# Expert routing table: pre-filled DRAM rows, full-width routed rows, and token ids read directly per block

A Trainium2 kernel in Tile, reviewed for correctness before it was run.

## The reference

~~~python
import numpy as np
import jax
import jax.numpy as jnp
def _softmax(x, axis=-1):
    return jax.nn.softmax(x, axis=axis)
def _gelu(x):
    return jax.nn.gelu(x, approximate=True)
def _silu(x):
    return jax.nn.silu(x)
def _sigmoid(x):
    return jax.nn.sigmoid(x)
def _layernorm(x, axis=-1, eps=1e-05):
    m = jnp.mean(x, axis=axis, keepdims=True)
    v = jnp.var(x, axis=axis, keepdims=True)
    return (x - m) / jnp.sqrt(v + eps)
def _scatter_add(tgt, idx, src, axis=0):
    return tgt.at[idx].add(src)
def _segment_sum(src, seg, n):
    return jax.ops.segment_sum(src, seg, n)
kernel_name = 'mk_adaln_d1_jaxref_r4_f38356'
def setup_inputs(seed: int=0):
    np.random.seed(seed)
    _w = jnp.asarray
    def _L0_attn_setup():
        import jax, jax.numpy as jnp
        import numpy as np
        HEADS = 16
        DIM_HEAD = 64
        SCALE = DIM_HEAD ** (-0.5)
        key = jax.random.key(seed)
        k1, k2, k3 = jax.random.split(key, 3)
        B, N, D = (4, 1024, 256)
        inner = HEADS * DIM_HEAD
        x = jax.random.normal(k1, (B, N, D), dtype=jnp.float32)
        w_qkv = jax.random.normal(k2, (D, 3 * inner), dtype=jnp.float32) * D ** (-0.5)
        w_out = jax.random.normal(k3, (inner, D), dtype=jnp.float32) * inner ** (-0.5)
        b_out = jnp.zeros((D,), dtype=jnp.float32)
        return {'x': x, 'w_qkv': w_qkv, 'w_out': w_out, 'b_out': b_out}
    _L0_attn_in = _L0_attn_setup()
    def _L0_ffn_setup():
        import jax, jax.numpy as jnp
        import numpy as np
        B, S, F, E, K = (4, 256, 256, 8, 2)
        H = 4 * F
        key = jax.random.key(seed)
        ks = jax.random.split(key, 7)
        def xavier(k, shape):
            fan_in, fan_out = (shape[-2], shape[-1])
            scale = jnp.sqrt(6.0 / (fan_in + fan_out))
            return jax.random.uniform(k, shape, jnp.float32, -scale, scale)
        return {'x': jax.random.normal(ks[0], (B, S, F), jnp.float32), 'Wg': xavier(ks[1], (F, E)), 'bg': jnp.zeros((E,), jnp.float32), 'W1': xavier(ks[2], (E, F, H)), 'b1': jnp.zeros((E, H), jnp.float32), 'W2': xavier(ks[3], (E, H, F)), 'b2': jnp.zeros((E, F), jnp.float32)}
    _L0_ffn_in = _L0_ffn_setup()
    _L0_c = _w((lambda *s: np.random.randn(*s).astype(np.float32) * 0.05)(1, 256))
    _L0_wmod = _w((lambda *s: np.random.randn(*s).astype(np.float32) * 0.05)(256, 6 * 256) * 256 ** (-0.5))
    _d = {'L0_attn_x': _L0_attn_in['x'], 'L0_attn_w_qkv': _L0_attn_in['w_qkv'], 'L0_attn_w_out': _L0_attn_in['w_out'], 'L0_attn_b_out': _L0_attn_in['b_out'], 'L0_ffn_Wg': _L0_ffn_in['Wg'], 'L0_ffn_bg': _L0_ffn_in['bg'], 'L0_ffn_W1': _L0_ffn_in['W1'], 'L0_ffn_b1': _L0_ffn_in['b1'], 'L0_ffn_W2': _L0_ffn_in['W2'], 'L0_ffn_b2': _L0_ffn_in['b2'], 'L0_c': _L0_c, 'L0_wmod': _L0_wmod}
    _x0 = _d['L0_attn_x']
    _d['L0_attn_x'] = jax.random.normal(jax.random.fold_in(jax.random.key(seed), 1), (1, 4096, 256), dtype=_x0.dtype)
    del _x0
    return _d
def reference(L0_attn_x, L0_attn_w_qkv, L0_attn_w_out, L0_attn_b_out, L0_ffn_Wg, L0_ffn_bg, L0_ffn_W1, L0_ffn_b1, L0_ffn_W2, L0_ffn_b2, L0_c, L0_wmod):
    def _L0_attn_ref(x, w_qkv, w_out, b_out):
        import jax, jax.numpy as jnp
        import numpy as np
        HEADS = 16
        DIM_HEAD = 64
        SCALE = DIM_HEAD ** (-0.5)
        B, N, D = x.shape
        inner = HEADS * DIM_HEAD
        qkv = x @ w_qkv
        q, k, v = jnp.split(qkv, 3, axis=-1)
        def to_heads(t):
            return t.reshape(B, N, HEADS, DIM_HEAD).transpose(0, 2, 1, 3)
        q, k, v = (to_heads(q), to_heads(k), to_heads(v))
        q = jax.nn.softmax(q * SCALE, axis=-1)
        k = jax.nn.softmax(k, axis=-2)
        context = jnp.einsum('bhnd,bhne->bhde', q, k)
        out = jnp.einsum('bhde,bhnd->bhne', context, v)
        out = out.transpose(0, 2, 1, 3).reshape(B, N, inner)
        return out @ w_out + b_out
    def _L0_ffn_ref(x, Wg, bg, W1, b1, W2, b2):
        import jax, jax.numpy as jnp
        import numpy as np
        B, S, F, E, K = (4, 256, 256, 8, 2)
        H = 4 * F
        gate_probs = jax.nn.softmax(x @ Wg + bg, axis=-1)
        k = K
        _, top_idx = jax.lax.top_k(gate_probs, k)
        expert_mask = jax.nn.one_hot(top_idx, gate_probs.shape[-1], dtype=gate_probs.dtype).sum(-2)
        selected = gate_probs * expert_mask
        selected = selected / (selected.sum(-1, keepdims=True) + 1e-08)
        h = jax.nn.gelu(jnp.einsum('bsf,efh->bseh', x, W1) + b1)
        expert_out = jnp.einsum('bseh,ehf->bsef', h, W2) + b2[None, None]
        return jnp.einsum('bsef,bse->bsf', expert_out, selected)
    x = L0_attn_x
    mod = (_silu(L0_c) @ L0_wmod).reshape(L0_c.shape[0], 6, 1, -1)
    sa, ca, ga, sb, cb, gb = (mod[:, 0], mod[:, 1], mod[:, 2], mod[:, 3], mod[:, 4], mod[:, 5])
    ga = (2 * (ga >= 0) - 1) * jnp.maximum(jnp.abs(ga), 0.25)
    gb = (2 * (gb >= 0) - 1) * jnp.maximum(jnp.abs(gb), 0.25)
    h = _layernorm(x, axis=-1) * (1 + ca) + sa
    x = x + ga * _L0_attn_ref(h, L0_attn_w_qkv, L0_attn_w_out, L0_attn_b_out)
    h = _layernorm(x, axis=-1) * (1 + cb) + sb
    x = x + gb * _L0_ffn_ref(h, L0_ffn_Wg, L0_ffn_bg, L0_ffn_W1, L0_ffn_b1, L0_ffn_W2, L0_ffn_b2)
    return x
_drawn_inputs = setup_inputs
def setup_inputs(seed=0):
    import zlib
    import numpy as np
    out = dict(_drawn_inputs(seed))
    spreads = {'L0_attn_b_out': (0.0, 0.32),
     'L0_ffn_bg': (0.0, 0.504),
     'L0_ffn_b1': (0.0, 0.512),
     'L0_ffn_b2': (0.0, 0.417)}
    factors = {}
    for name, (base, spread) in spreads.items():
        noise = np.random.default_rng([zlib.crc32(name.encode()), seed]).standard_normal(out[name].shape)
        drawn = base * np.exp(spread * noise) if base else spread * noise
        out[name] = jnp.asarray(drawn.astype(out[name].dtype))
    for name, factor in factors.items():
        out[name] = (out[name] * factor).astype(out[name].dtype)
    return out
~~~

## The kernel before

This version read memory that it had not written, or went out of bounds:

~~~text
RuntimeError: Attempt to read data for sbuf tensor row_2354 (id: 274) accessed memory that's potentially conflicting with
  - wqk_138 (line 135, id: 40)
~~~

~~~python
from contextlib import ExitStack
import concourse.bass as bass
import concourse.tile as tile
from concourse import mybir
from concourse.masks import make_identity
from concourse._compat import with_exitstack
from concourse.ap import dram_disjoint_views
from concourse.bass import IndirectOffsetOnAxis, ds
FP = mybir.dt.float32
I32 = mybir.dt.int32
ENG = mybir.EngineType
AF = mybir.ActivationFunctionType
ALU = mybir.AluOpType
AX = mybir.AxisListType
P = 128
EPS = 1e-5
HEADS = 16
DH = 64
TPC = 4
BLK = 256
BT = BLK // P
@with_exitstack
def adaln_block_kernel(
    ctx: ExitStack,
    tc: tile.TileContext,
    x: bass.AP,
    w_qkv: bass.AP,
    w_out: bass.AP,
    b_out: bass.AP,
    wg: bass.AP,
    bg: bass.AP,
    w1: bass.AP,
    b1: bass.AP,
    w2: bass.AP,
    b2: bass.AP,
    c: bass.AP,
    wmod: bass.AP,
    out: bass.AP,
):
    nc = tc.nc
    _, N, D = x.shape
    INNER = HEADS * DH
    E, _, H = w1.shape
    KB = D // P
    HB = H // P
    PAIRS = HEADS // 2
    CH = TPC * P
    NCH = N // CH
    NT = N // P
    CT = 2
    PPB = 3
    CW = P + 1
    SCALE = DH ** (-0.5)
    NB = 2 * N // BLK + E - 1
    ROW = D + E + 8
    NOWHERE = 1 << 20
    xv = x[0].rearrange("(c p t) d -> c p t d", p=P, t=TPC)
    ov = out[0].rearrange("(c p t) d -> c p t d", p=P, t=TPC)
    const = ctx.enter_context(tc.tile_pool(name="const", bufs=1))
    small = ctx.enter_context(tc.tile_pool(name="small", bufs=4))
    ps_a = ctx.enter_context(tc.tile_pool(name="ps_a", bufs=5, space=bass.MemoryType.PSUM))
    ps_b = ctx.enter_context(tc.tile_pool(name="ps_b", bufs=3, space=bass.MemoryType.PSUM))
    ident = const.tile([P, P], FP, tag="ident", name="ident")
    make_identity(nc, ident)
    ones = const.tile([P, P], FP, tag="ones", name="ones")
    nc.gpsimd.memset(ones, 1.0)
    rank = const.tile([P, 1, E], FP, tag="rank", name="rank")
    for e in range(E):
        nc.gpsimd.memset(rank[:, :, e : e + 1], float(E - e))
    xs = [const.tile([P, TPC, D], FP, tag=f"x{i}", name=f"x{i}") for i in range(NCH)]
    hT = [const.tile([P, KB, CH], FP, tag=f"hT{i}", name=f"hT{i}") for i in range(NCH)]
    mv = const.tile([P, NT, 2], FP, tag="mv", name="mv")
    rstd = const.tile([P, NT], FP, tag="rstd", name="rstd")
    mod_sb = const.tile([P, 4, KB], FP, tag="mod_sb", name="mod_sb")
    ga_bc = const.tile([P, D], FP, tag="ga_bc", name="ga_bc")
    gb_bc = const.tile([P, D], FP, tag="gb_bc", name="gb_bc")
    gab = const.tile([1, D], FP, tag="gab", name="gab")
    b2g = const.tile([E, D], FP, tag="b2g", name="b2g")
    b1T = const.tile([P, E * HB], FP, tag="b1T", name="b1T")
    wg_sb = const.tile([P, KB, E], FP, tag="wg_sb", name="wg_sb")
    bg_bc = const.tile([P, 1, E], FP, tag="bg_bc", name="bg_bc")
    routed = tc.dram_tile([E * N, ROW], FP, name="routed")
    b1_d = tc.dram_tile([E, P, HB], FP, name="b1_d")
    b2_d = tc.dram_tile([E, D], FP, name="b2_d")
    before = const.tile([P, P], FP, tag="before", name="before")
    nc.gpsimd.memset(before, 1.0)
    nc.gpsimd.affine_select(
        before, before, pattern=[[1, P]], compare_op=ALU.is_gt, fill=0.0, base=0, channel_multiplier=-1
    )
    token = const.tile([P, NCH, TPC], I32, tag="token", name="token")
    nc.gpsimd.iota(token, pattern=[[CH, NCH], [1, TPC]], base=0, channel_multiplier=TPC)
    ints = const.tile([P, NB + BT + E], I32, tag="ints", name="ints")
    nc.gpsimd.iota(ints[:, :NB], pattern=[[1, NB]], base=0, channel_multiplier=0)
    nc.gpsimd.iota(ints[:, NB : NB + BT], pattern=[[P, BT]], base=0, channel_multiplier=1)
    nc.gpsimd.iota(ints[:, NB + BT :], pattern=[[1, E]], base=0, channel_multiplier=0)
    nums = const.tile([P, NB + BT + E], FP, tag="nums", name="nums")
    nc.vector.tensor_copy(nums, ints)
    blk_no, slot_no, exp_no = nums[:, :NB], nums[:, NB : NB + BT], nums[:, NB + BT :]
    region = const.tile([P, 1, E], FP, tag="region", name="region")
    nc.vector.tensor_scalar(region[:, 0, :], exp_no, float(N), None, ALU.mult)
    for i in range(NCH):
        nc.sync.dma_start(xs[i], xv[i])
    def transpose_chunk(src, i: int, col_scale: int, col_shift: int):
        for kb in range(KB):
            pt = ps_b.tile([P, CH], FP, tag="b", name="pt")
            for t in range(TPC):
                nc.tensor.transpose(
                    pt[:, t * P : (t + 1) * P], src[:, t, kb * P : (kb + 1) * P], ident
                )
            nc.scalar.activation(
                hT[i][:, kb, :],
                pt,
                AF.Identity,
                bias=mod_sb[:, col_shift, kb : kb + 1],
                scale=mod_sb[:, col_scale, kb : kb + 1],
            )
    def stats(i: int, t: int):
        st = small.tile([P, 6], FP, tag="st", name="st")
        nc.vector.bn_stats(st, xs[i][:, t, :])
        nc.vector.bn_aggr(mv[:, i * TPC + t, :], st)
    def finish_stats():
        nc.vector.tensor_scalar(rstd, mv[:, :, 1], EPS, None, ALU.add)
        nc.scalar.activation(rstd, rstd, AF.Sqrt)
        nc.vector.reciprocal(rstd, rstd)
    def normalise(pool, i: int):
        xn = pool.tile([P, TPC, D], FP, tag="xn", name="xn")
        for t in range(TPC):
            n = i * TPC + t
            nc.vector.tensor_scalar(
                xn[:, t, :], xs[i][:, t, :], mv[:, n, 0:1], rstd[:, n : n + 1],
                ALU.subtract, ALU.mult,
            )
        return xn
    with tc.tile_pool(name="attn", bufs=1) as attn:
        wqk = attn.tile([P, KB, 2 * INNER], FP, tag="wqk", name="wqk")
        wvT = attn.tile([P, PAIRS, D], FP, tag="wvT", name="wvT")
        wo = attn.tile([P, PAIRS, D], FP, tag="wo", name="wo")
        weff = attn.tile([P, KB, D], FP, tag="weff", name="weff")
        ctx_acc = attn.tile([P, PAIRS, CW], FP, tag="ctx_acc", name="ctx_acc")
        with tc.tile_pool(name="setup", bufs=1) as setup:
            c_row = setup.tile([KB, P], FP, tag="c_row", name="c_row")
            wm = setup.tile([P, KB, 6 * D], FP, tag="wm", name="wm")
            wv = setup.tile([P, KB, INNER], FP, tag="wv", name="wv")
            b1_rows = setup.tile([E * HB, P], FP, tag="b1_rows", name="b1_rows")
            bo_row = setup.tile([1, D], FP, tag="bo_row", name="bo_row")
            b2_rows = setup.tile([E, D], FP, tag="b2_rows", name="b2_rows")
            qkv_v = w_qkv.rearrange("(kb p) f -> p kb f", p=P)
            nc.scalar.dma_start(c_row, c[0].rearrange("(kb p) -> kb p", p=P))
            nc.scalar.dma_start(wm, wmod.rearrange("(kb p) f -> p kb f", p=P))
            nc.scalar.dma_start(wqk[:, :, INNER:], qkv_v[:, :, INNER : 2 * INNER])
            nc.scalar.dma_start(wqk[:, :, :INNER], qkv_v[:, :, :INNER])
            nc.scalar.dma_start(wv, qkv_v[:, :, 2 * INNER :])
            nc.gpsimd.dma_start(bo_row, b_out.rearrange("(o f) -> o f", o=1))
            nc.gpsimd.dma_start(b1_rows, b1.rearrange("e (hb p) -> (e hb) p", p=P))
            nc.gpsimd.dma_start(b2_rows, b2)
            nc.gpsimd.dma_start(wg_sb, wg.rearrange("(kb p) e -> p kb e", p=P))
            nc.gpsimd.dma_start(bg_bc, bg.rearrange("(o e) -> o e", o=1).partition_broadcast(P))
            nc.gpsimd.dma_start(wo, w_out.rearrange("(q p) f -> p q f", p=P))
            pc = ps_a.tile([P, KB], FP, tag="a", name="pc")
            nc.tensor.transpose(pc, c_row, ident[:KB, :KB])
            cT = setup.tile([P, KB], FP, tag="cT", name="cT")
            nc.vector.tensor_copy(cT, pc)
            sig = setup.tile([P, KB], FP, tag="sig", name="sig")
            nc.scalar.activation(sig, cT, AF.Exp, scale=-1.0)
            nc.vector.tensor_scalar(sig, sig, 1.0, None, ALU.add)
            nc.vector.reciprocal(sig, sig)
            sc = setup.tile([P, KB], FP, tag="sc", name="sc")
            nc.vector.tensor_tensor(sc, cT, sig, ALU.mult)
            sc_bc = setup.tile([P, KB, P], FP, tag="sc_bc", name="sc_bc")
            for kb in range(KB):
                nc.vector.tensor_scalar(sc_bc[:, kb, :], ones, sc[:, kb : kb + 1], None, ALU.mult)
            pm = ps_a.tile([P, 4, KB], FP, tag="a", name="pm")
            for j, m in enumerate((0, 1, 3, 4)):
                for fb in range(KB):
                    for kb in range(KB):
                        nc.tensor.matmul(
                            pm[:, j, fb : fb + 1],
                            wm[:, kb, m * D + fb * P : m * D + (fb + 1) * P],
                            sc[:, kb : kb + 1],
                            start=(kb == 0),
                            stop=(kb == KB - 1),
                        )
            nc.vector.tensor_copy(mod_sb, pm)
            for j in (1, 3):
                nc.vector.tensor_scalar(mod_sb[:, j, :], mod_sb[:, j, :], 1.0, None, ALU.add)
            for m, g_bc in ((2, ga_bc), (5, gb_bc)):
                pg = ps_a.tile([P, D], FP, tag="a", name="pg")
                for kb in range(KB):
                    nc.tensor.matmul(
                        pg,
                        sc_bc[:, kb, :],
                        wm[:, kb, m * D : (m + 1) * D],
                        start=(kb == 0),
                        stop=(kb == KB - 1),
                    )
                g = setup.tile([P, D], FP, tag=f"g{m}", name=f"g{m}")
                nc.vector.tensor_copy(g, pg)
                mag = setup.tile([P, D], FP, tag=f"mag{m}", name=f"mag{m}")
                nc.vector.tensor_scalar(mag, g, -1.0, None, ALU.mult)
                nc.vector.tensor_tensor(mag, mag, g, ALU.max)
                nc.vector.tensor_scalar(mag, mag, 0.25, None, ALU.max)
                nc.vector.tensor_scalar(g, g, 0.0, 2.0, ALU.is_ge, ALU.mult)
                nc.vector.tensor_scalar(g, g, -1.0, None, ALU.add)
                nc.vector.tensor_tensor(g_bc, g, mag, ALU.mult)
            nc.vector.tensor_tensor(gab, bo_row, ga_bc[0:1, :], ALU.mult)
            nc.vector.tensor_tensor(b2g, b2_rows, gb_bc[0:E, :], ALU.mult)
            pb = ps_a.tile([P, E * HB], FP, tag="a", name="pb")
            nc.tensor.transpose(pb, b1_rows, ident[: E * HB, : E * HB])
            nc.vector.tensor_copy(b1T, pb)
            nc.sync.dma_start(
                b1_d.rearrange("e p h -> p e h"), b1T.rearrange("p (e h) -> p e h", e=E)
            )
            nc.sync.dma_start(b2_d, b2g)
            for q in range(0, PAIRS, 2):
                pv = ps_a.tile([P, 2, D], FP, tag="a", name="pv")
                for j in range(2):
                    for kb in range(KB):
                        nc.tensor.transpose(
                            pv[:, j, kb * P : (kb + 1) * P],
                            wv[:, kb, (q + j) * P : (q + j + 1) * P],
                            ident,
                        )
                nc.vector.tensor_copy(wvT[:, q : q + 2, :], pv)
        kmax = attn.tile([P, PAIRS, NCH], FP, tag="kmax", name="kmax")
        nkmax = attn.tile([P, PAIRS], FP, tag="nkmax", name="nkmax")
        nk_bc = attn.tile([P, INNER], FP, tag="nk_bc", name="nk_bc")
        for i in range(NCH):
            for t in range(TPC):
                stats(i, t)
        finish_stats()
        with tc.tile_pool(name="ln1", bufs=2) as ln1:
            for i in range(NCH):
                transpose_chunk(normalise(ln1, i), i, 1, 0)
                for q in range(PAIRS):
                    pk = ps_a.tile([P, CH], FP, tag="a", name="pkT")
                    for kb in range(KB):
                        nc.tensor.matmul(
                            pk,
                            wqk[:, kb, INNER + q * P : INNER + (q + 1) * P],
                            hT[i][:, kb, :],
                            start=(kb == 0),
                            stop=(kb == KB - 1),
                        )
                    nc.vector.tensor_reduce(kmax[:, q, i : i + 1], pk, AX.X, ALU.max)
            nc.vector.tensor_reduce(nkmax, kmax, AX.X, ALU.max, negate=True)
            for half in range(2):
                pn = ps_a.tile([P, 4, P], FP, tag="a", name="pn")
                for j in range(4):
                    q = half * 4 + j
                    diag = ln1.tile([P, P], FP, tag="diag", name="diag")
                    nc.vector.tensor_scalar(diag, ident, nkmax[:, q : q + 1], None, ALU.mult)
                    nc.tensor.matmul(pn[:, j, :], ones, diag, start=True, stop=True)
                nc.vector.tensor_copy(
                    nk_bc[:, half * 512 : (half + 1) * 512], pn.rearrange("p j n -> p (j n)")
                )
        with tc.tile_pool(name="qk", bufs=2 * CT) as qkp:
            for n0 in range(0, NT, CT):
                tiles = []
                for n in range(n0, n0 + CT):
                    i, t = divmod(n, TPC)
                    h_t = hT[i][:, :, t * P : (t + 1) * P]
                    qs = qkp.tile([P, PAIRS, CW], FP, tag="qs", name="qs")
                    ek = qkp.tile([P, INNER], FP, tag="ek", name="ek")
                    nc.gpsimd.memset(qs[:, :, P : P + 1], 1.0)
                    qv = qs[:, :, :P].rearrange("p q (h d) -> p q h d", d=DH)
                    qmax = small.tile([P, PAIRS, 2, 1], FP, tag="qmax", name="qmax")
                    qsum = small.tile([P, PAIRS, 2, 1], FP, tag="qsum", name="qsum")
                    for half in range(2):
                        pq = ps_a.tile([P, 4, 2, DH], FP, tag="a", name="pq")
                        for kb in range(KB):
                            nc.tensor.matmul(
                                pq.rearrange("p q h d -> p (q h d)"),
                                h_t[:, kb, :],
                                wqk[:, kb, half * 512 : (half + 1) * 512],
                                start=(kb == 0),
                                stop=(kb == KB - 1),
                            )
                        qh = slice(half * 4, half * 4 + 4)
                        nc.vector.tensor_reduce(qmax[:, qh, :, :], pq, AX.X, ALU.max)
                        nc.vector.tensor_tensor(
                            qv[:, qh, :, :],
                            pq,
                            qmax[:, qh, :, :].to_broadcast([P, 4, 2, DH]),
                            ALU.subtract,
                        )
                    nc.scalar.activation(qs[:, :, :P], qs[:, :, :P], AF.Exp, scale=SCALE)
                    for half in range(2):
                        pk = ps_a.tile([P, 512], FP, tag="a", name="pk")
                        for kb in range(KB):
                            nc.tensor.matmul(
                                pk,
                                h_t[:, kb, :],
                                wqk[:, kb, INNER + half * 512 : INNER + (half + 1) * 512],
                                start=(kb == 0),
                                stop=(kb == KB - 1),
                            )
                        cols = slice(half * 512, (half + 1) * 512)
                        nc.vector.tensor_tensor(ek[:, cols], pk, nk_bc[:, cols], ALU.add)
                    nc.scalar.activation(ek, ek, AF.Exp)
                    nc.vector.tensor_reduce(qsum, qv, AX.X, ALU.add)
                    nc.vector.reciprocal(qsum, qsum)
                    nc.gpsimd.tensor_tensor(
                        qv, qv, qsum.to_broadcast([P, PAIRS, 2, DH]), ALU.mult
                    )
                    tiles.append((qs, ek))
                for q0 in range(0, PAIRS, PPB):
                    nq = min(PPB, PAIRS - q0)
                    pctx = ps_b.tile([P, PPB, CW], FP, tag="b", name="pctx")
                    for j in range(nq):
                        q = q0 + j
                        for k, (qs, ek) in enumerate(tiles):
                            nc.tensor.matmul(
                                pctx[:, j, :],
                                ek[:, q * P : (q + 1) * P],
                                qs[:, q, :],
                                start=(k == 0),
                                stop=(k == CT - 1),
                            )
                    acc = ctx_acc[:, q0 : q0 + nq, :]
                    if n0 == 0:
                        nc.vector.tensor_copy(acc, pctx[:, :nq, :])
                    else:
                        nc.vector.tensor_tensor(acc, acc, pctx[:, :nq, :], ALU.add)
        with tc.tile_pool(name="fold", bufs=1) as fold:
            zr = fold.tile([P, PAIRS, 1], FP, tag="zr", name="zr")
            ctxn = fold.tile([P, PAIRS, P], FP, tag="ctxn", name="ctxn")
            m_sb = fold.tile([P, PAIRS, D], FP, tag="m_sb", name="m_sb")
            nc.vector.reciprocal(zr, ctx_acc[:, :, P : P + 1])
            nc.gpsimd.memset(ctxn, 0.0)
            for hh in range(2):
                r = slice(hh * DH, (hh + 1) * DH)
                nc.vector.tensor_tensor(
                    ctxn[r, :, r], ctx_acc[r, :, r], zr[r].to_broadcast([DH, PAIRS, DH]), ALU.mult
                )
            for q in range(0, PAIRS, 2):
                pm2 = ps_a.tile([P, 2, D], FP, tag="a", name="pm2")
                for j in range(2):
                    nc.tensor.matmul(
                        pm2[:, j, :], ctxn[:, q + j, :], wo[:, q + j, :], start=True, stop=True
                    )
                nc.vector.tensor_copy(m_sb[:, q : q + 2, :], pm2)
            for kb in range(KB):
                pw = ps_a.tile([P, D], FP, tag="a", name="pw")
                for q in range(PAIRS):
                    nc.tensor.matmul(
                        pw,
                        wvT[:, q, kb * P : (kb + 1) * P],
                        m_sb[:, q, :],
                        start=(q == 0),
                        stop=(q == PAIRS - 1),
                    )
                nc.vector.tensor_tensor(weff[:, kb, :], pw, ga_bc, ALU.mult)
        for i in range(NCH):
            for t in range(TPC):
                po = ps_a.tile([P, D], FP, tag="a", name="po")
                for kb in range(KB):
                    nc.tensor.matmul(
                        po,
                        hT[i][:, kb, t * P : (t + 1) * P],
                        weff[:, kb, :],
                        start=(kb == 0),
                        stop=False,
                    )
                nc.tensor.matmul(po, ones[0:1, :], gab, start=False, stop=True)
                nc.vector.tensor_tensor(xs[i][:, t, :], xs[i][:, t, :], po, ALU.add)
                stats(i, t)
            nc.sync.dma_start(ov[i], xs[i])
        finish_stats()
    gate = ctx.enter_context(tc.tile_pool(name="gate", bufs=2))
    table = ctx.enter_context(tc.tile_pool(name="table", bufs=1))
    lists = dram_disjoint_views(routed, 2 * NT)
    seen = table.tile([P, E], FP, tag="seen", name="seen")
    nc.vector.memset(seen, 0.0)
    full = [P, TPC, E]
    def per_token(name):
        return gate.tile([P, TPC, 1], FP, tag=name, name=name)
    def per_expert(name):
        return gate.tile(full, FP, tag=name, name=name)
    def first_greatest(hot, src, name):
        best = per_token(f"{name}_best")
        nc.vector.tensor_reduce(best, src, AX.X, ALU.max)
        nc.vector.tensor_tensor(hot, src, best.to_broadcast(full), ALU.is_equal)
        nc.vector.tensor_tensor(hot, hot, rank.to_broadcast(full), ALU.mult)
        nc.vector.tensor_reduce(best, hot, AX.X, ALU.max)
        nc.vector.tensor_tensor(hot, hot, best.to_broadcast(full), ALU.is_equal)
    for i in range(NCH):
        row = gate.tile([P, TPC, ROW], FP, tag="row", name="row")
        for t in range(TPC):
            n = i * TPC + t
            nc.vector.tensor_scalar(
                row[:, t, :D], xs[i][:, t, :], mv[:, n, 0:1], rstd[:, n : n + 1],
                ALU.subtract, ALU.mult,
            )
        transpose_chunk(row, i, 3, 2)
        pl = ps_b.tile(full, FP, tag="b", name="pl")
        for t in range(TPC):
            for kb in range(KB):
                nc.tensor.matmul(
                    pl[:, t, :],
                    hT[i][:, kb, t * P : (t + 1) * P],
                    wg_sb[:, kb, :],
                    start=(kb == 0),
                    stop=(kb == KB - 1),
                )
        prob = per_expert("prob")
        nc.vector.tensor_tensor(prob, pl, bg_bc.to_broadcast(full), ALU.add)
        top = per_token("top")
        nc.vector.tensor_reduce(top, prob, AX.X, ALU.max)
        nc.vector.tensor_tensor(prob, prob, top.to_broadcast(full), ALU.subtract)
        nc.scalar.activation(prob, prob, AF.Exp)
        tot = per_token("tot")
        nc.vector.tensor_reduce(tot, prob, AX.X, ALU.add)
        nc.vector.reciprocal(tot, tot)
        nc.vector.tensor_tensor(prob, prob, tot.to_broadcast(full), ALU.mult)
        hots = gate.tile([P, 2, TPC, E], FP, tag="hots", name="hots")
        first_greatest(hots[:, 0], prob, "hot1")
        rest = per_expert("rest")
        nc.vector.scalar_tensor_tensor(rest, hots[:, 0], -4.0, prob, ALU.mult, ALU.add)
        first_greatest(hots[:, 1], rest, "hot2")
        both = per_expert("both")
        nc.vector.tensor_tensor(both, hots[:, 0], hots[:, 1], ALU.add)
        sel = row[:, :, D : D + E]
        nc.vector.tensor_tensor(sel, prob, both, ALU.mult)
        nc.vector.tensor_reduce(tot, sel, AX.X, ALU.add)
        nc.vector.tensor_scalar(tot, tot, 1e-8, None, ALU.add)
        nc.vector.reciprocal(tot, tot)
        nc.vector.tensor_tensor(sel, sel, tot.to_broadcast(full), ALU.mult)
        nc.vector.tensor_copy(row[:, :, D + E : D + E + 1].bitcast(I32), token[:, i, :].unsqueeze(2))
        upto = per_expert("upto")
        for t in range(TPC):
            nc.vector.tensor_copy(upto[:, t, :], seen)
            nc.vector.tensor_tensor(seen, seen, both[:, t, :], ALU.add)
        pp = ps_b.tile(full, FP, tag="b", name="pp")
        flat = "p t e -> p (t e)"
        nc.tensor.matmul(
            pp.rearrange(flat), before, both.rearrange(flat), start=True, stop=False
        )
        nc.tensor.matmul(pp.rearrange(flat), ones, upto.rearrange(flat), start=False, stop=True)
        place = per_expert("place")
        nc.vector.tensor_tensor(place, pp, region.to_broadcast(full), ALU.add)
        dest = gate.tile([P, 2, TPC, 1], FP, tag="dest", name="dest")
        for k in range(2):
            nc.vector.tensor_tensor(hots[:, k], hots[:, k], place, ALU.mult)
        nc.vector.tensor_reduce(dest, hots, AX.X, ALU.add)
        dest_i = gate.tile([P, 2, TPC], I32, tag="dest_i", name="dest_i")
        nc.vector.tensor_copy(dest_i, dest[:, :, :, 0])
        for t in range(TPC):
            for k in range(2):
                nc.gpsimd.indirect_dma_start(
                    lists[(i * TPC + t) * 2 + k],
                    IndirectOffsetOnAxis(ap=dest_i[:, k, t : t + 1], axis=0),
                    row[:, t, :],
                    None,
                )
    pn = ps_b.tile([P, E], FP, tag="b", name="pcnt")
    nc.tensor.matmul(pn, ones, seen, start=True, stop=True)
    cnt = table.tile([P, 1, E], FP, tag="cnt", name="cnt")
    nc.vector.tensor_copy(cnt[:, 0, :], pn)
    cnt_i = table.tile([P, E], I32, tag="cnt_i", name="cnt_i")
    nc.vector.tensor_scalar(cnt[:, 0, :], cnt[:, 0, :], float(BLK - 1), None, ALU.add)
    nc.vector.tensor_copy(cnt_i, cnt[:, 0, :])
    nc.vector.tensor_scalar(cnt[:, 0, :], cnt[:, 0, :], float(BLK - 1), None, ALU.subtract)
    nc.vector.tensor_scalar(
        cnt_i, cnt_i, BLK.bit_length() - 1, None, ALU.arith_shift_right
    )
    ends = table.tile([P, 1, E], FP, tag="ends", name="ends")
    starts = table.tile([P, 1, E], FP, tag="starts", name="starts")
    nblk = table.tile([P, E], FP, tag="nblk", name="nblk")
    nc.vector.tensor_copy(nblk, cnt_i)
    nc.vector.tensor_copy(ends[:, 0, :], nblk)
    for e in range(1, E):
        nc.vector.tensor_tensor(
            ends[:, 0, e : e + 1], ends[:, 0, e : e + 1], ends[:, 0, e - 1 : e], ALU.add
        )
    nc.vector.tensor_tensor(starts[:, 0, :], ends[:, 0, :], nblk, ALU.subtract)
    wide = [P, NB, E]
    def wide_tile(name):
        return table.tile(wide, FP, tag=name, name=name)
    jb = blk_no.unsqueeze(2).to_broadcast(wide)
    mine = wide_tile("mine")
    off = wide_tile("off")
    tmp = wide_tile("tmp")
    nc.vector.tensor_tensor(mine, jb, starts.to_broadcast(wide), ALU.is_ge)
    nc.vector.tensor_tensor(tmp, jb, ends.to_broadcast(wide), ALU.is_lt)
    nc.vector.tensor_tensor(mine, mine, tmp, ALU.mult)
    nc.vector.tensor_tensor(off, jb, starts.to_broadcast(wide), ALU.subtract)
    nc.vector.tensor_scalar(off, off, float(BLK), None, ALU.mult)
    info = table.tile([P, 3, NB], FP, tag="info", name="info")
    nc.vector.tensor_tensor(tmp, off, region.to_broadcast(wide), ALU.add)
    nc.vector.tensor_tensor(tmp, tmp, mine, ALU.mult)
    nc.vector.tensor_reduce(info[:, 0, :], tmp, AX.X, ALU.add)
    nc.vector.tensor_tensor(tmp, mine, exp_no.unsqueeze(1).to_broadcast(wide), ALU.mult)
    nc.vector.tensor_reduce(info[:, 1, :], tmp, AX.X, ALU.add)
    nc.vector.tensor_tensor(tmp, cnt.to_broadcast(wide), off, ALU.subtract)
    nc.vector.tensor_tensor(tmp, tmp, mine, ALU.mult)
    nc.vector.tensor_reduce(info[:, 2, :], tmp, AX.X, ALU.add)
    where = table.tile([P, 2, NB], I32, tag="where", name="where")
    nc.vector.tensor_copy(where, info[:, 0:2, :])
    wpool = ctx.enter_context(tc.tile_pool(name="experts", bufs=2))
    bpool = ctx.enter_context(tc.tile_pool(name="block", bufs=2))
    rows_out = out[0]
    w1_v = w1.rearrange("e (kb p) h -> e p kb h", p=P)
    w2_v = w2.rearrange("e (hb p) f -> e p hb f", p=P)
    IN_RANGE = "the table holds rows and experts that exist"
    def load(b: int):
        first = nc.values_load(
            where[0:1, 0, b : b + 1], engines=[ENG.SP], min_val=0, max_val=E * N - BLK,
            skip_runtime_bounds_check_because=IN_RANGE,
        )
        e = nc.values_load(
            where[0:1, 1, b : b + 1], engines=[ENG.SP], min_val=0, max_val=E - 1,
            skip_runtime_bounds_check_because=IN_RANGE,
        )
        xg = bpool.tile([P, BT, ROW], FP, tag="xg", name="xg")
        nc.sync.dma_start(xg, routed[ds(first, BLK), :].rearrange("(j p) w -> p j w", p=P))
        w1_sb = wpool.tile([P, KB, H], FP, tag="w1", name="w1_sb")
        nc.sync.dma_start(w1_sb, w1_v[ds(e, 1)].squeeze(0))
        b1_sb = bpool.tile([P, HB], FP, tag="b1", name="b1_sb")
        nc.sync.dma_start(b1_sb, b1_d[ds(e, 1)].squeeze(0))
        w2_sb = wpool.tile([P, HB, D], FP, tag="w2", name="w2_sb")
        nc.sync.dma_start(w2_sb, w2_v[ds(e, 1)].squeeze(0))
        b2_sb = bpool.tile([P, D], FP, tag="b2", name="b2_sb")
        nc.sync.dma_start(b2_sb, b2_d[ds(e, 1)].squeeze(0).partition_broadcast(P))
        return xg, w1_sb, b1_sb, w2_sb, b2_sb
    def prepare(b: int, xg, w1_sb, b1_sb, w2_sb, b2_sb):
        xT = bpool.tile([P, KB, BLK], FP, tag="xT", name="xT")
        for kb in range(KB):
            pt = ps_b.tile([P, BLK], FP, tag="b", name="ptb")
            for j in range(BT):
                nc.tensor.transpose(
                    pt[:, j * P : (j + 1) * P], xg[:, j, kb * P : (kb + 1) * P], ident
                )
            nc.scalar.activation(
                xT[:, kb, :], pt, AF.Identity,
                bias=mod_sb[:, 2, kb : kb + 1], scale=mod_sb[:, 3, kb : kb + 1],
            )
        held = bpool.tile([P, BT], I32, tag="held", name="held")
        nc.vector.tensor_scalar(held, slot_no, info[:, 2, b : b + 1], None, ALU.is_lt)
        who = bpool.tile([P, BT], I32, tag="who", name="who")
        nc.vector.memset(who, NOWHERE)
        nc.vector.copy_predicated(who, held, xg[:, :, D + E].bitcast(I32))
        g = bpool.tile([P, BT, E], FP, tag="g", name="g")
        nc.vector.tensor_tensor(
            g, xg[:, :, D : D + E], mine[:, b : b + 1, :].to_broadcast([P, BT, E]), ALU.mult
        )
        gs = bpool.tile([P, BT], FP, tag="gs", name="gs")
        nc.vector.tensor_reduce(gs, g, AX.X, ALU.add)
        return xT, who, gs
    def hidden(xT, b1_sb, w1_sb):
        gl = bpool.tile([P, HB, BLK], FP, tag="gl", name="gl")
        for hb in range(HB):
            ph = ps_a.tile([P, BLK], FP, tag="a", name="ph")
            for kb in range(KB):
                nc.tensor.matmul(
                    ph,
                    w1_sb[:, kb, hb * P : (hb + 1) * P],
                    xT[:, kb, :],
                    start=(kb == 0),
                    stop=(kb == KB - 1),
                )
            nc.scalar.activation(
                gl[:, hb, :], ph, AF.Gelu_apprx_tanh, bias=b1_sb[:, hb : hb + 1]
            )
        return gl
    def project(gl, w2_sb, b2_sb, who, gs):
        acc = bpool.tile([P, BT, D], FP, tag="acc", name="acc")
        for j in range(BT):
            nc.gpsimd.indirect_dma_start(
                acc[:, j, :], None, rows_out, IndirectOffsetOnAxis(ap=who[:, j : j + 1], axis=0),
                bounds_check=N - 1, oob_is_err=False,
            )
        for j in range(BT):
            nc.vector.scalar_tensor_tensor(
                acc[:, j, :], b2_sb, gs[:, j : j + 1], acc[:, j, :], ALU.mult, ALU.add
            )
        sent = []
        for j in range(BT):
            py = ps_b.tile([P, D], FP, tag="b", name="py")
            for hb in range(HB):
                nc.tensor.matmul(
                    py,
                    gl[:, hb, j * P : (j + 1) * P],
                    w2_sb[:, hb, :],
                    start=(hb == 0),
                    stop=(hb == HB - 1),
                )
            y = bpool.tile([P, D], FP, tag="y", name="y")
            nc.vector.scalar_tensor_tensor(y, py, gs[:, j : j + 1], gb_bc, ALU.mult, ALU.mult)
            nc.vector.tensor_tensor(acc[:, j, :], acc[:, j, :], y, ALU.add)
            ins = nc.gpsimd.indirect_dma_start(
                rows_out, IndirectOffsetOnAxis(ap=who[:, j : j + 1], axis=0), acc[:, j, :], None,
                bounds_check=N - 1, oob_is_err=False,
            )
            for other in sent:
                tc.declare_no_dep(
                    ins.ins, other.ins, reason="a token is at most once among an expert's rows"
                )
            sent.append(ins)
    pending = None
    nxt = load(0)
    for b in range(NB):
        cur = nxt
        if b + 1 < NB:
            nxt = load(b + 1)
        xT, who, gs = prepare(b, *cur)
        _, w1_sb, b1_sb, w2_sb, b2_sb = cur
        gl = hidden(xT, b1_sb, w1_sb)
        if pending is not None:
            project(*pending)
        pending = (gl, w2_sb, b2_sb, who, gs)
    project(*pending)
_INS = [
    "L0_attn_x", "L0_attn_w_qkv", "L0_attn_w_out", "L0_attn_b_out", "L0_ffn_Wg", "L0_ffn_bg",
    "L0_ffn_W1", "L0_ffn_b1", "L0_ffn_W2", "L0_ffn_b2", "L0_c", "L0_wmod",
]
_OUTS = [((1, 4096, 256), "float32")]
def kernel(**inputs):
    import numpy as _np
    import concourse.bacc as _bacc
    import concourse.tile as _tile
    from concourse import mybir as _mybir
    from concourse.bass_utils import run_bass_kernel_spmd as _run
    nc = _bacc.Bacc("TRN2", target_bir_lowering=False, num_devices=1)
    arrays, args = {}, []
    for name in _INS:
        a = _np.ascontiguousarray(inputs[name])
        arrays[f"in_{name}_dram"] = a
        args.append(nc.dram_tensor(f"in_{name}_dram", a.shape, _mybir.dt.from_np(a.dtype), kind="ExternalInput").ap())
    for i, (shape, dtype) in enumerate(_OUTS):
        dt = _mybir.dt.from_np(_np.dtype(dtype))
        args.append(nc.dram_tensor(f"out_{i}_dram", shape, dt, kind="ExternalOutput").ap())
    with _tile.TileContext(nc) as tc:
        adaln_block_kernel(tc, *args)
    r = _run(nc, [arrays], core_ids=[0])
    got = tuple(r.results[0][f"out_{i}_dram"] for i in range(len(_OUTS)))
    return got[0]
~~~

## The change

Every row of the DRAM table `routed` is first filled from a small SBUF tile, `pad`, holding zero data, zero gates and the out-of-range token id `NOWHERE`. Each routed row then writes all of its columns, with the token id repeated over the eight trailing words. A slot that no token takes therefore drops out of the final gather and scatter through the bounds check. The per-block count, the slot comparison and the predicated copy are no longer needed, so `who` is a plain copy of the loaded ids.

~~~diff
--- before.py
+++ after.py
@@ -88,15 +88,18 @@
         before, before, pattern=[[1, P]], compare_op=ALU.is_gt, fill=0.0, base=0, channel_multiplier=-1
     )
     token = const.tile([P, NCH, TPC], I32, tag="token", name="token")
     nc.gpsimd.iota(token, pattern=[[CH, NCH], [1, TPC]], base=0, channel_multiplier=TPC)
-    ints = const.tile([P, NB + BT + E], I32, tag="ints", name="ints")
+    PADS = 4
+    pad = const.tile([P, 1, PADS, ROW], FP, tag="pad", name="pad")
+    nc.vector.memset(pad, 0.0)
+    nc.gpsimd.memset(pad[:, 0, :, D + E :].bitcast(I32), NOWHERE)
+    ints = const.tile([P, NB + E], I32, tag="ints", name="ints")
     nc.gpsimd.iota(ints[:, :NB], pattern=[[1, NB]], base=0, channel_multiplier=0)
-    nc.gpsimd.iota(ints[:, NB : NB + BT], pattern=[[P, BT]], base=0, channel_multiplier=1)
-    nc.gpsimd.iota(ints[:, NB + BT :], pattern=[[1, E]], base=0, channel_multiplier=0)
-    nums = const.tile([P, NB + BT + E], FP, tag="nums", name="nums")
+    nc.gpsimd.iota(ints[:, NB :], pattern=[[1, E]], base=0, channel_multiplier=0)
+    nums = const.tile([P, NB + E], FP, tag="nums", name="nums")
     nc.vector.tensor_copy(nums, ints)
-    blk_no, slot_no, exp_no = nums[:, :NB], nums[:, NB : NB + BT], nums[:, NB + BT :]
+    blk_no, exp_no = nums[:, :NB], nums[:, NB:]
     region = const.tile([P, 1, E], FP, tag="region", name="region")
     nc.vector.tensor_scalar(region[:, 0, :], exp_no, float(N), None, ALU.mult)
     for i in range(NCH):
         nc.sync.dma_start(xs[i], xv[i])
@@ -155,8 +158,13 @@
             nc.gpsimd.dma_start(b2_rows, b2)
             nc.gpsimd.dma_start(wg_sb, wg.rearrange("(kb p) e -> p kb e", p=P))
             nc.gpsimd.dma_start(bg_bc, bg.rearrange("(o e) -> o e", o=1).partition_broadcast(P))
             nc.gpsimd.dma_start(wo, w_out.rearrange("(q p) f -> p q f", p=P))
+            pads_v = routed.rearrange("(z g p r) w -> z p g (r w)", p=P, r=PADS, g=4)
+            for z in range(E * N // (4 * P * PADS)):
+                nc.sync.dma_start(
+                    pads_v[z], pad.rearrange("p o r w -> p o (r w)").to_broadcast([P, 4, PADS * ROW])
+                )
             pc = ps_a.tile([P, KB], FP, tag="a", name="pc")
             nc.tensor.transpose(pc, c_row, ident[:KB, :KB])
             cT = setup.tile([P, KB], FP, tag="cT", name="cT")
             nc.vector.tensor_copy(cT, pc)
@@ -424,9 +432,12 @@
         nc.vector.tensor_reduce(tot, sel, AX.X, ALU.add)
         nc.vector.tensor_scalar(tot, tot, 1e-8, None, ALU.add)
         nc.vector.reciprocal(tot, tot)
         nc.vector.tensor_tensor(sel, sel, tot.to_broadcast(full), ALU.mult)
-        nc.vector.tensor_copy(row[:, :, D + E : D + E + 1].bitcast(I32), token[:, i, :].unsqueeze(2))
+        nc.vector.tensor_copy(
+            row[:, :, D + E :].bitcast(I32),
+            token[:, i, :].unsqueeze(2).to_broadcast([P, TPC, ROW - D - E]),
+        )
         upto = per_expert("upto")
         for t in range(TPC):
             nc.vector.tensor_copy(upto[:, t, :], seen)
             nc.vector.tensor_tensor(seen, seen, both[:, t, :], ALU.add)
@@ -484,19 +495,16 @@
     nc.vector.tensor_tensor(tmp, jb, ends.to_broadcast(wide), ALU.is_lt)
     nc.vector.tensor_tensor(mine, mine, tmp, ALU.mult)
     nc.vector.tensor_tensor(off, jb, starts.to_broadcast(wide), ALU.subtract)
     nc.vector.tensor_scalar(off, off, float(BLK), None, ALU.mult)
-    info = table.tile([P, 3, NB], FP, tag="info", name="info")
+    info = table.tile([P, 2, NB], FP, tag="info", name="info")
     nc.vector.tensor_tensor(tmp, off, region.to_broadcast(wide), ALU.add)
     nc.vector.tensor_tensor(tmp, tmp, mine, ALU.mult)
     nc.vector.tensor_reduce(info[:, 0, :], tmp, AX.X, ALU.add)
     nc.vector.tensor_tensor(tmp, mine, exp_no.unsqueeze(1).to_broadcast(wide), ALU.mult)
     nc.vector.tensor_reduce(info[:, 1, :], tmp, AX.X, ALU.add)
-    nc.vector.tensor_tensor(tmp, cnt.to_broadcast(wide), off, ALU.subtract)
-    nc.vector.tensor_tensor(tmp, tmp, mine, ALU.mult)
-    nc.vector.tensor_reduce(info[:, 2, :], tmp, AX.X, ALU.add)
     where = table.tile([P, 2, NB], I32, tag="where", name="where")
-    nc.vector.tensor_copy(where, info[:, 0:2, :])
+    nc.vector.tensor_copy(where, info)
     wpool = ctx.enter_context(tc.tile_pool(name="experts", bufs=2))
     bpool = ctx.enter_context(tc.tile_pool(name="block", bufs=2))
     rows_out = out[0]
     w1_v = w1.rearrange("e (kb p) h -> e p kb h", p=P)
@@ -533,13 +541,10 @@
             nc.scalar.activation(
                 xT[:, kb, :], pt, AF.Identity,
                 bias=mod_sb[:, 2, kb : kb + 1], scale=mod_sb[:, 3, kb : kb + 1],
             )
-        held = bpool.tile([P, BT], I32, tag="held", name="held")
-        nc.vector.tensor_scalar(held, slot_no, info[:, 2, b : b + 1], None, ALU.is_lt)
         who = bpool.tile([P, BT], I32, tag="who", name="who")
-        nc.vector.memset(who, NOWHERE)
-        nc.vector.copy_predicated(who, held, xg[:, :, D + E].bitcast(I32))
+        nc.vector.tensor_copy(who, xg[:, :, D + E].bitcast(I32))
         g = bpool.tile([P, BT, E], FP, tag="g", name="g")
         nc.vector.tensor_tensor(
             g, xg[:, :, D : D + E], mine[:, b : b + 1, :].to_broadcast([P, BT, E]), ALU.mult
         )
~~~

## The check

The check is the build for the chip, then a run in the instruction-level simulator with its race detector on. The run must end, and the outputs must be finite and agree with the reference within bounds. The ways it can end:

A. it passes
B. a data race: two accesses to the same memory (SBUF, PSUM or DRAM) that nothing orders, a PSUM bank conflict among them
C. a semaphore race: a wait that different increments can meet, or an increment or clear that is not ordered with a wait and can change what the wait sees
D. deadlock or hang: instructions wait on each other for ever, whether the build finds the cycle, the simulator stops, or the run times out
E. NaN or inf turns up in an output or on the way
F. wrong values: finite, but they differ from the reference by more than the check allows
G. a read of memory that was never written or still holds another tile's data, or an access out of bounds
H. the build refuses the kernel: no space, an operand or instruction that the hardware rules do not allow, or a check of the builder such as low-precision accumulation
I. the chip stops the program with an error

## The review, before the run

**The earlier refusal.** `row` has ROW = 256 + 8 + 8 = 272 columns. `normalise`-style writes cover 0..255, `sel` covers 256..263, and the new copy to `row[:, :, D + E :].bitcast(I32)` covers 264..271. The source broadcast is [P, 4, 8], which matches. The scatter of `row[:, t, :]` now reads only written bytes.

**Pre-fill geometry.** `"(z g p r) w -> z p g (r w)"` with g=4, p=128, r=4 gives 2048 rows per z. The loop count is 32768 / 2048 = 16, so all rows are covered once. Both sides are [128, 4, 1088], and the repeated dimension is on the source, which is allowed. `pad` costs 4352 bytes per partition. The const pool is near 77 KB, and the widest later phase is about 160 KB of roughly 208 KB.

**Order on `pad`.** VectorE zeroes it, GpSimd overwrites the tail, and SP reads it. It is one tile, so Tile orders all three. With bufs=1 it is never recycled.

**Order on `routed`.** There are 16 fills on SP, then 64 scatters through `lists = dram_disjoint_views(routed, 2 * NT)`, then loads of `routed[ds(first, BLK), :]`. The views must be free of each other but still conflict with the parent. The loads already relied on that; the fills rely on the same relation in the other direction. Destinations are unique: `before` keeps column > partition, `upto` counts earlier columns, and counts up to 4096 are exact in fp32.

**Token ids.** `who` is an int32 copy on VectorE. The Trainium skill's VectorE page says integers are exact only below 2^24. Both 4095 and 1<<20 are safe.

**Blocks past the last expert block.** NB = 8192/256 + 7 = 39. An unused block has `mine` = 0, so `where` gives row 0 and expert 0. Formerly `held` made every id NOWHERE; now `who` names real tokens of expert 0. `g` is multiplied by `mine`, so `gs` = 0. `acc` becomes the gathered row plus zeros and is written back unchanged. Gathers and scatters on `rows_out` from different blocks stay ordered. Only the two scatters of one block are exempt, and their tokens are distinct. This is wasted work, not wrong work.

**Pad slots.** Zero data passes through the affine, GELU and matmuls as finite values, `gs` is 0, and the final scatter skips NOWHERE. 2^20 × 1024 bytes stays below 2^31.

**Least trusted place.** `acc` is a fresh tile, filled by a gather with `bounds_check=N - 1, oob_is_err=False`. In an expert's last partial block, the pad partitions are skipped. `scalar_tensor_tensor(acc[:, j, :], b2_sb, gs[:, j : j + 1], acc[:, j, :], ...)` then reads all 128 partitions with no memset before it. If a skipped row does not count as written, the simulator could refuse the read. If the DMA's SBUF operand counts as written whole, stale rows are read and later dropped by the scatter. With about 1024 rows per expert, both `acc` slots are probably filled completely by blocks 0 and 1, so stale data should be finite. No line closes this doubt; the change leaves the gather as it was.

**Slots.** `load(b+2)` needs the `w2` and `b2` buffers that `project(b)` frees, and `project(b)` needs nothing behind that load on SP. `who`, `gs` and `gl` each have two live tiles at bufs=2. `held` was removed, and nothing new shares a tag.

**PSUM and build rules.** PSUM use is untouched: 5 + 3 banks, each accumulation group closed before the next starts in its bank. Bitcasts keep the element size, and `to_broadcast` follows forms already used. `tensor_copy(where, info)` is [P, 2, NB] on both sides.

**Numerics.** Unselected gates are zero, ties go to the lowest expert, and b2 carries both gb and the gate. The attention fold is unchanged.

Chances: A 0.60, B 0.07, C 0.01, D 0.02, E 0.04, F 0.07, G 0.15, H 0.03, I 0.01.

Forecast: A

## The result

The version passed the check.

## Why

**The `row` tile.** The earlier version was refused with "Attempt to read data for sbuf tensor row_2354 (id: 274) accessed memory that's potentially conflicting with" `wqk_138`. A row has ROW = 256 + 8 + 8 = 272 words. That version wrote 0..255 (normalised data), 256..263 (`sel`) and word 264 (token id). The scatter of `row[:, t, :]` read all 272, so words 265..271 still held bytes of a tile from a closed pool. The new copy to `row[:, :, D + E :].bitcast(I32)` writes 264..271. A target of `D + E : D + E + 1` would leave the same seven words unwritten.

**Unused table slots.** `who` now takes the id straight from `xg[:, :, D + E].bitcast(I32)`, with no count test. That needs every slot no token takes to hold `NOWHERE`. The fill writes 16 × 2048 = 32768 = E * N rows, each once. A shorter loop would leave rows unfilled, and a loaded slot among them that no token took would give an id from memory never written.

A partial block cannot run into another expert's rows. Each region is 4096 rows, blocks start at multiples of 256 inside it, and `before` plus `upto` place tokens densely from its start.

**Fill, scatter, load.** The fills go out on SP through `routed.rearrange(...)`, the scatters on GpSimd through `lists[...]`, and the loads on SP through `routed[ds(first, BLK), :]`. Tile must order parent against views in both directions. A fill landing after a scatter would erase a token. The run had its race detector on and its values agreed, so that order held here.

**Blocks past the last expert block.** These were inert before because every id became `NOWHERE`. `where` is zero for them, as it was before, so they load the first rows of expert 0, and the ids in those rows are now kept. `mine` is zero, so `gs` is zero, and the gathered output row is written back as it came.

This is safe only while gather and scatter on `rows_out` stay ordered between blocks. `declare_no_dep` names only scatters in `sent`, which is rebuilt in every `project` call. The gathers keep their edges. A declaration that freed a block's gather from an earlier block's scatter would let such a write-back undo a real update.

**`pad`.** VectorE zeroes the tile, GpSimd overwrites the tail, and SP reads it. All three act on one const tile, which Tile orders.

**`acc` in a partial block.** The gather skips partitions whose id is `NOWHERE`, and `scalar_tensor_tensor` then reads all 128. The run passed, so the simulator accepted this wherever a partial block arose. Whether it counts the whole destination of a bounds-checked gather as written, or accepts the read for another reason, is not shown.

What those partitions hold cannot reach a result. `acc` goes only through elementwise operations, each partition on its own, and the scatter drops the same ids. Feeding `acc` to a matmul would end that isolation.

**Not settled.** The earlier run stopped at `row`, so it says nothing of its `held` and `copy_predicated` path or of its unfilled table. The new row copy without the fill was not run.

## On a chip

The Trainium skill's page "DMA: Bandwidth & Descriptors" asks for unique destination indices within one indirect scatter, and a partial block's scatter repeats `NOWHERE`. By the code those entries are dropped by `bounds_check=N - 1, oob_is_err=False`, but nothing shown runs that on a chip. Nor does anything shown say what the skipped partitions of `acc` hold there; the code discards them whatever they are.

## The review in hindsight

The forecast was right. The deciding step was counting the columns of `row` against its writers: 0..255, 256..263 and 264..271 make 272, which closes the earlier refusal. Following the spare blocks through `mine` to `gs` = 0 mattered as much, because the change silently turned their dropped ids into real ones.

One flaw is real. The doubt about `acc` was met with "With about 1024 rows per expert, both `acc` slots are probably filled completely by blocks 0 and 1, so stale data should be finite." The rows per expert depend on the inputs and were not computed.

The review's other remark, that stale rows are dropped by the scatter, is the firmer argument against wrong values. `acc` is read only by elementwise instructions and by a scatter using the same ids as the gather, so even a NaN in a skipped partition stays there and is dropped. That does not answer whether the simulator would refuse the read or report a NaN on the way, so keeping 0.15 on G was fair.

## What to carry to other kernels

When a tile is sent out whole by DMA, list the column ranges its writers cover and compare their union with the width read; one unwritten padding word can be enough for a refusal. When a run-time mask gives way to a sentinel stored in memory, check that the fill covers every slot, that fills are ordered before the real writes, and that trips the mask used to silence still do no harm. After a gather that may skip rows, follow the skipped partitions to the end and confirm that nothing mixes partitions before they are dropped.
